# A change to a kernel

A Trainium2 kernel in raw Bass. Each change is traced through the code before it is run; then its result is given, and at the end why.

## The inputs

From the reference program:

~~~python
kernel_name = 'mk_xattn_seq_d2_seqx_r8_ad8e8a'
~~~

The reference program's inputs, by name, type and shape:

~~~text
x: float32 [16, 128, 128]
ctx_1024: float32 [16, 128, 128]
mask_Bx1x1xS2_if1: int32 [16, 1, 1, 128]
mask_Bx1xSxS2_if1: int32 [16, 1, 128, 128]
L0_xattn_sa_wq: float32 [128, 128]
L0_xattn_sa_bq: float32 [128]
L0_xattn_sa_wk: float32 [128, 128]
L0_xattn_sa_bk: float32 [128]
L0_xattn_sa_wv: float32 [128, 128]
L0_xattn_sa_bv: float32 [128]
L0_xattn_sa_wo: float32 [128, 128]
L0_xattn_sa_bo: float32 [128]
L0_xattn_ca_wq: float32 [128, 128]
L0_xattn_ca_bq: float32 [128]
L0_xattn_ca_wk: float32 [128, 128]
L0_xattn_ca_bk: float32 [128]
L0_xattn_ca_wv: float32 [128, 128]
L0_xattn_ca_bv: float32 [128]
L0_xattn_ca_wo: float32 [128, 128]
L0_xattn_ca_bo: float32 [128]
L0_xattn_ffn_w1: float32 [512, 128]
L0_xattn_ffn_b1: float32 [512]
L0_xattn_ffn_w2: float32 [128, 512]
L0_xattn_ffn_b2: float32 [128]
L0_xattn_ln1_g: float32 [128]
L0_xattn_ln1_b: float32 [128]
L0_xattn_ln2_g: float32 [128]
L0_xattn_ln2_b: float32 [128]
L0_xattn_ln3_g: float32 [128]
L0_xattn_ln3_b: float32 [128]
L1_xattn_Wq: float32 [128, 128]
L1_xattn_bq: float32 [128]
L1_xattn_Wk: float32 [128, 128]
L1_xattn_bk: float32 [128]
L1_xattn_Wv: float32 [128, 128]
L1_xattn_bv: float32 [128]
L1_xattn_Wo: float32 [128, 128]
L1_xattn_bo: float32 [128]
L1_xattn_ln_gamma: float32 [128]
L1_xattn_ln_beta: float32 [128]
~~~

## The kernel

This version passes the check below.

~~~python
import concourse.bass as bass
from concourse import mybir
from contextlib import ExitStack
F32 = mybir.dt.float32
BF16 = mybir.dt.bfloat16
I32 = mybir.dt.int32
U32 = mybir.dt.uint32
ALU = mybir.AluOpType
ACT = mybir.ActivationFunctionType
AX = mybir.AxisListType
B, S, D, H, DK, FF = 16, 128, 128, 16, 8, 512
PAIRS = H // 2
LAYERS = 3
GB = 4
GT = GB * S
NG = B // GB
UNITS, GROUPS = LAYERS * B, LAYERS * NG
CH = H // 4
NPROD = 6
Q_PART = [0, 0, 0, 1, 1, 2]
K_PART = [0, 1, 2, 0, 1, 0]
MASK_ROW = 16 * NPROD
MAX_ROW = MASK_ROW + 1
K_SCORES = MAX_ROW
SCALE = float(1.0 / DK ** 0.5)
NEG = -float(2 ** 30)
EPS = 1e-5
STACKS = 3
PROBS = 6
LEAD = 3
WQ, WK, WV, WO, W1, W2 = 0, 3 * D, 6 * D, 9 * D, 12 * D, 12 * D + FF
WCOLS = W2 + FF
VBQ, VBK, VBV, VB1, VG, VB = 0, 3, 6, 9, 13, 16
VCOLS = 19
R_BOSA, R_G, R_B, R_BO = 0, 1, 5, 9
ROWS = 12
BK_S, BK_ST, BK_PV, BK_X, BK_G, BK_Y = 0, 2, 4, 5, 6, 7
def schedule():
    tasks = []
    for g in range(GROUPS):
        s = 4 * g
        tasks += [(s - 8, 2, "K", g), (s - 8, 3, "V", g), (s - 7, 3, "Q", g)]
        if g < NG:
            tasks += [(s - 7, 1, "A", g)]
        else:
            tasks += [(s - 7, 2, "X", g)]
        if g >= 2 * NG:
            tasks += [(s - 9, 0, "FX", g), (s - 9, 1, "H0", g), (s - 9, 2, "H1", g), (s - 9, 3, "H2", g),
                      (s - 8, 0, "H3", g), (s - 8, 1, "F2", g)]
    return sorted(tasks)
def build(nc, x_tok, x_t, ctx_t, mask_k, mask_qk, weights, vectors, rows, k_rows, q_rows, ident_in, out):
    tasks = schedule()
    index = {(kind, g): n for n, (_, _, kind, g) in enumerate(tasks)}
    at = {(slot, step): (kind, g) for slot, step, kind, g in tasks}
    first_slot, last_slot = -8, UNITS + 3
    steps = [(s, i) for s in range(first_slot, last_slot + 1) for i in range(CH)]
    ctx = ExitStack()
    with ctx:
        def sb(name, shape, dt=F32):
            return ctx.enter_context(nc.sbuf_tensor(name, shape, dt))
        def sem(name):
            return ctx.enter_context(nc.semaphore(name))
        w = sb("w", [128, WCOLS])
        vec = sb("vec", [128, VCOLS])
        row = sb("row", [128, ROWS, D])
        ident = sb("ident", [128, 128])
        identb = sb("identb", [128, 128], BF16)
        xt = sb("xt", [128, B * S])
        ct = sb("ct", [128, B * S])
        res = sb("res", [128, B, D])
        norm = sb("norm", [128, B, D])
        rsum = sb("rsum", [128, 2, GB, D])
        stat = sb("stat", [128, GB, 6])
        mv = sb("mv", [128, GB, 2])
        fstat = sb("fstat", [128, GB, 6])
        fmv = sb("fmv", [128, GB, 2])
        rstd = sb("rstd", [128, 2, GB])
        vareps = sb("vareps", [128, 2, GB])
        mhalf = sb("mhalf", [128, GB])
        xg = sb("xg", [128, GT])
        hid = sb("hid", [128, 4, GT])
        qst = [sb(f"qst{n}", [128, PAIRS, GT], BF16) for n in range(STACKS)]
        kst = [sb(f"kst{n}", [128, PAIRS, 2, GT], BF16) for n in range(STACKS)]
        vst = [sb(f"vst{n}", [128, GB, H, 32]) for n in range(STACKS)]
        full = {m: sb(f"full{m}", [128, GT]) for m in "QK"}
        rest = {m: sb(f"rest{m}", [128, GT]) for m in "QK"}
        part = {m: sb(f"part{m}", [128, 3, GT], BF16) for m in "QK"}
        probs = sb("probs", [128, PROBS, 4, S])
        qscale = sb("qscale", [128, GT])
        cscale = sb("cscale", [128, B])
        anyk = sb("anyk", [128, B], BF16)
        anyf = sb("anyf", [128, B])
        mqk = sb("mqk", [128, B, S], BF16)
        mk = sb("mk", [128, B, S], BF16)
        zrow = sb("zrow", [1, GT], BF16)
        negm = sb("negm", [128, LEAD, H])
        nrest = sb("nrest", [128, 2, H])
        nparts = sb("nparts", [128, 2, 3, H], BF16)
        mt = sb("mt", [48, 2, S], BF16)
        o9 = sb("o9", [128, CH, S])
        rec = sb("rec", [128, H])
        onorm = sb("onorm", [128, D])
        onT = sb("onT", [128, S])
        fin = sb("fin", [128, 2, GB, D])
        ps = ctx.enter_context(nc.psum_tensor("ps", [128, 8, 512], F32))
        mqk_in = norm[:, :, :].bitcast(I32)
        mk_in = hid[:, :, :].bitcast(I32).rearrange("p a (b k) -> p (a b) k", k=S)
        ld_w, ld_vec, ld_row, ld_id = sem("ld_w"), sem("ld_vec"), sem("ld_row"), sem("ld_id")
        ld_x, ld_c, ld_res, ld_mqk, ld_mk = sem("ld_x"), sem("ld_c"), sem("ld_res"), sem("ld_mqk"), sem("ld_mk")
        zeroed = [sem(f"zeroed{n}") for n in range(STACKS)]
        ld_rows = [sem(f"ld_rows{n}") for n in range(STACKS)]
        stacked = [sem(f"stacked{n}") for n in range(STACKS)]
        ident_ready, const_ready, masks_ready = sem("ident_ready"), sem("const_ready"), sem("masks_ready")
        mask_step, bias_rows = sem("mask_step"), sem("bias_rows")
        g_ready, g_evac = sem("g_ready"), sem("g_evac")
        s_ready, max_done = sem("s_ready"), sem("max_done")
        nparts_step, nparts_done, mt_ready, mt_evac = sem("nparts_step"), sem("nparts_done"), sem("mt_ready"), sem("mt_evac")
        max_loaded = [sem("max_loaded0"), sem("max_loaded1")]
        st_ready, exp_done, pv_done, o9_evac = sem("st_ready"), sem("exp_done"), sem("pv_done"), sem("o9_evac")
        ox_ready, rec_done, onorm_done, ot_ready, ot_evac = (
            sem("ox_ready"), sem("rec_done"), sem("onorm_done"), sem("ot_ready"), sem("ot_evac"))
        wo_ready, resid_done, stat_done, mv_done = sem("wo_ready"), sem("resid_done"), sem("stat_done"), sem("mv_done")
        fres_done, fstat_done, fmv_done = sem("fres_done"), sem("fstat_done"), sem("fmv_done")
        vareps_done, rstd_done, norm_done, gain_done, res_done = (
            sem("vareps_done"), sem("rstd_done"), sem("norm_done"), sem("gain_done"), sem("res_done"))
        p1 = {m: sem(f"part1_{m}") for m in "QK"}
        r1 = {m: sem(f"rest_{m}") for m in "QK"}
        p2 = {m: sem(f"part2_{m}") for m in "QK"}
        p3 = {m: sem(f"part3_{m}") for m in "QK"}
        fin_ready, stored = sem("fin_ready"), [sem("stored0"), sem("stored1")]
        def dmas_before(g):
            return sum(18 + (1 if mask_dma(o) else 0) for o in range(g % STACKS, g, STACKS))
        def mask_dma(g):
            return NG <= g < 2 * NG or 2 * NG <= g < 2 * NG + STACKS
        def all_stacked(g):
            return 16 * (dmas_before(g) + 18 + (1 if mask_dma(g) else 0))
        def norm_index(layer, g):
            return norm_order.index((layer, g))
        norm_order = []
        for s, i in steps:
            u = s - 3
            if i == 2 and 0 <= u < UNITS and u % 4 == 3:
                norm_order.append((u // B, (u // 4) % NG))
            if i == 3 and at.get((s, 1), ("", 0))[0] == "F2":
                norm_order.append(("F", at[(s, 1)][1] % NG))
        res_order = [(0, g) for g in range(NG)]
        for layer, g in norm_order:
            if layer != 2:
                res_order.append(({0: 1, 1: "F", "F": 2}[layer], g))
        source = {1: 0, 2: "F"}
        block = ctx.enter_context(nc.Block())
        @block.sync
        def _(sp):
            sp.dma_start(xt[:, :], x_t).then_inc(ld_x, 16)
            sp.dma_start(w[:, :], weights).then_inc(ld_w, 16)
            sp.dma_start(vec[:, :], vectors).then_inc(ld_vec, 16)
            sp.dma_start(ident[:, :], ident_in).then_inc(ld_id, 16)
            sp.dma_start(mqk_in, mask_qk.rearrange("b q k -> q b k")).then_inc(ld_mqk, 16)
            for n in range(STACKS):
                sp.wait_ge(zeroed[n], 2)
                sp.dma_start(kst[n][MASK_ROW:128, :, :, :], k_rows).then_inc(ld_rows[n], 16)
                sp.dma_start(qst[n][MASK_ROW:128, :, :], q_rows).then_inc(ld_rows[n], 16)
                if n == 0:
                    sp.dma_start(res[:, :, :], x_tok.rearrange("b t d -> t b d")).then_inc(ld_res, 16)
                    sp.dma_start(row[:, :, :], rows.partition_broadcast(128)).then_inc(ld_row, 16)
                if n == 1:
                    sp.dma_start(ct[:, :], ctx_t).then_inc(ld_c, 16)
                    sp.dma_start(mk_in, mask_k.partition_broadcast(128)).then_inc(ld_mk, 16)
            def stack_free(g):
                if g >= STACKS:
                    sp.wait_ge(st_ready, 4 * CH * (g - STACKS + 1))
                else:
                    sp.wait_ge(ld_rows[g], 32)
            def stack_k(g, c):
                for a in range(2):
                    sp.dma_start(kst[g % STACKS][16 * c + 8 * a:16 * c + 8 * a + 8, :, a, :],
                                 part["K"][64 * a:64 * a + 64, K_PART[c], :]).then_inc(stacked[g % STACKS], 16)
            def stack_q(g, c):
                sp.dma_start(qst[g % STACKS][16 * c:16 * c + 16, :, :],
                             part["Q"][:, Q_PART[c], :]).then_inc(stacked[g % STACKS], 16)
            for s, i in steps:
                if i == 3 and 0 <= s + 2 < UNITS:
                    u = s + 2
                    g, b = u // 4, u % 4
                    sp.wait_ge(mt_evac, u + 1)
                    sp.dma_start(qst[g % STACKS][MAX_ROW:MAX_ROW + 6, :, b * S:(b + 1) * S],
                                 mt[:, u % 2, :]).then_inc(max_loaded[u % 2], 16)
                if (s + 7) % 4 == 0 and i == 3 or (s + 6) % 4 == 0 and i < 3:
                    g, n = ((s + 7) // 4, 0) if i == 3 else ((s + 6) // 4, i + 1)
                    if 0 <= g < GROUPS and n < 3:
                        if n == 0:
                            stack_free(g)
                            sp.wait_ge(p3["K"], g + 1)
                            if mask_dma(g):
                                src = zrow[0:1, :]
                                if g < 2 * NG:
                                    sp.wait_ge(bias_rows, 1)
                                    src = mk[0:1, :, :].rearrange("p b k -> p (b k)")[:, (g % NG) * GT:(g % NG + 1) * GT]
                                sp.dma_start(kst[g % STACKS][MASK_ROW:MASK_ROW + 1, :, :, :].rearrange("o p a t -> o (p a) t"),
                                             src.unsqueeze(1).to_broadcast([1, 2 * PAIRS, GT])).then_inc(stacked[g % STACKS], 16)
                        stack_k(g, 2 * n)
                        stack_k(g, 2 * n + 1)
                if (s + 5) % 4 == 0 and i < 3:
                    g = (s + 5) // 4
                    if 0 <= g < GROUPS:
                        if i == 0:
                            sp.wait_ge(p3["Q"], g + 1)
                        stack_q(g, 2 * i)
                        stack_q(g, 2 * i + 1)
                if i == 3 and 0 <= s - 3 and s - 3 < UNITS and s - 3 >= 2 * B and (s - 3) % 4 == 3:
                    g = (s - 3 - 2 * B) // 4
                    sp.wait_ge(fin_ready, g + 1)
                    sp.dma_start(out[GB * g:GB * g + GB].rearrange("b t d -> t b d"),
                                 fin[:, g % 2, :, :]).then_inc(stored[g % 2], 16)
            sp.wait_ge(stored[0], 16 * (NG // 2))
            sp.wait_ge(stored[1], 16 * (NG // 2))
        @block.tensor
        def _(pe):
            mm = nc.tensor.matmul
            def scores(u, i):
                g, b, n = u // 4, u % 4, CH * u + i
                q, k, tok = qst[g % STACKS], kst[g % STACKS], slice(b * S, (b + 1) * S)
                if b == 0 and i == 0:
                    pe.wait_ge(stacked[g % STACKS], all_stacked(g))
                    if g < STACKS:
                        pe.wait_ge(ld_rows[g], 32)
                if n >= 2:
                    pe.wait_ge(max_done, n - 1)
                bank = ps[:, BK_S + n % 2, :]
                masked = u < B
                if masked:
                    if n == 0:
                        pe.wait_ge(masks_ready, 1)
                        pe.wait_ge(ident_ready, 1)
                    mm(bank.rearrange("p (h k) -> p h k", h=4), identb[:, :],
                       mqk[:, u, :].unsqueeze(1).to_broadcast([128, 4, S]), start=True, stop=False, skip_group_check=True)
                for j in range(2):
                    p = 2 * i + j
                    last = mm(bank[:, 256 * j:256 * j + 256].rearrange("p (a k) -> p a k", a=2), q[0:K_SCORES, p, tok],
                              k[0:K_SCORES, p, :, tok], start=not masked, stop=True, skip_group_check=True)
                last.then_inc(s_ready, 1)
            def shifted_scores(u, i):
                g, b, n = u // 4, u % 4, CH * u + i
                q, k, tok = qst[g % STACKS], kst[g % STACKS], slice(b * S, (b + 1) * S)
                if i == 0:
                    pe.wait_ge(max_loaded[u % 2], 16 * (u // 2 + 1))
                if n >= 2:
                    pe.wait_ge(exp_done, n - 1)
                bank = ps[:, BK_ST + n % 2, :]
                masked = u < B
                if masked:
                    mm(bank.rearrange("p (h q) -> p h q", h=4), mqk[:, u, :],
                       identb[:, :].unsqueeze(1).to_broadcast([128, 4, S]), start=True, stop=False, skip_group_check=True)
                for c in range(4):
                    p, a = 2 * i + c // 2, c % 2
                    last = mm(bank[:, c * S:(c + 1) * S], k[:, p, a, tok], q[:, p, tok],
                              start=not masked, stop=True, skip_group_check=True)
                last.then_inc(st_ready, 1)
            def values(n):
                u, i = n // CH, n % CH
                g, b = u // 4, u % 4
                pe.wait_ge(exp_done, n + 1)
                if i == 0:
                    if b == 0:
                        pe.wait_ge(g_evac, index["V", g] + 1)
                    if u > 0:
                        pe.wait_ge(o9_evac, u)
                    else:
                        pe.wait_ge(const_ready, 1)
                for c in range(4):
                    last = mm(ps[32 * c:32 * c + 32, BK_PV, i * S:(i + 1) * S], vst[g % STACKS][:, b, 4 * i + c, :],
                              probs[:, n % PROBS, c, :], start=True, stop=True, tile_position=(0, 32 * c))
                last.then_inc(pv_done, 1)
            def transposed_rows(source_rows, g, n):
                pe.wait_ge(norm_done, n + 1)
                for b in range(GB):
                    last = nc.tensor.transpose(ps[:, BK_G, b * S:(b + 1) * S], source_rows[:, GB * (g % NG) + b, :], ident[:, :])
                return last
            def group_task(kind, g):
                layer, gg = g // NG, g % NG
                n = index[kind, g]
                if n > 0:
                    pe.wait_ge(g_evac, n)
                bank = ps[:, BK_G, :]
                ctxs = xt if layer == 0 else ct
                tok = slice(gg * GT, (gg + 1) * GT)
                if kind in "KV" and g == NG:
                    pe.wait_ge(ld_c, 16)
                if kind == "A":
                    pe.wait_ge(mask_step, 2)
                    pe.wait_ge(ident_ready, 1)
                    for b in range(GB):
                        last = mm(bank[:, b * S:(b + 1) * S], anyk[:, GB * gg + b:GB * gg + b + 1].to_broadcast([128, 128]),
                                  identb[:, :], start=True, stop=True)
                elif kind == "K":
                    if g == 0:
                        pe.wait_ge(ld_w, 16)
                        pe.wait_ge(ld_x, 16)
                    last = mm(bank, w[:, WK + layer * D:WK + (layer + 1) * D], ctxs[:, tok], start=True, stop=True)
                elif kind == "V":
                    for b in range(GB):
                        last = mm(bank[:, b * D:(b + 1) * D], ctxs[:, (GB * gg + b) * S:(GB * gg + b + 1) * S],
                                  w[:, WV + layer * D:WV + (layer + 1) * D], start=True, stop=True)
                elif kind == "Q":
                    if layer > 0:
                        pe.wait_ge(g_evac, index["X", g] + 1)
                    src = xt[:, tok] if layer == 0 else xg[:, :]
                    last = mm(bank, w[:, WQ + layer * D:WQ + (layer + 1) * D], src, start=True, stop=True)
                elif kind == "X":
                    last = transposed_rows(norm, g, norm_index(source[layer], gg))
                elif kind == "FX":
                    last = transposed_rows(norm, g, norm_index(1, gg))
                elif kind[0] == "H":
                    j = int(kind[1])
                    pe.wait_ge(g_evac, index["FX", g] + 1)
                    last = mm(bank, w[:, W1 + j * 128:W1 + (j + 1) * 128], xg[:, :], start=True, stop=True)
                else:
                    pe.wait_ge(g_evac, index["H3", g] + 1)
                    for b in range(GB):
                        for j in range(4):
                            last = mm(bank[:, b * D:(b + 1) * D], hid[:, j, b * S:(b + 1) * S],
                                      w[:, W2 + j * D:W2 + (j + 1) * D], start=j == 0, stop=j == 3)
                last.then_inc(g_ready, 1)
            for s, i in steps:
                if 0 <= s + LEAD < UNITS:
                    scores(s + LEAD, i)
                if 0 <= s < UNITS:
                    shifted_scores(s, i)
                n = CH * s + i - 2
                if 0 <= n < CH * UNITS:
                    values(n)
                if i == 2 and 0 <= s + 2 < UNITS:
                    u = s + 2
                    pe.wait_ge(nparts_done, u + 1)
                    if u > 3:
                        pe.wait_ge(onorm_done, u - 3)
                    elif u > 0:
                        pe.wait_ge(mt_evac, u)
                    if u == 0:
                        pe.wait_ge(ident_ready, 1)
                    nc.tensor.transpose(ps[0:48, BK_X, 0:S // 2].bitcast(BF16), nparts[:, u % 2, :, :].rearrange("p n h -> p (n h)"),
                                        identb[:, :]).then_inc(mt_ready, 1)
                if i == 3 and 0 <= s - 1 < UNITS:
                    u = s - 1
                    pe.wait_ge(o9_evac, u + 1)
                    pe.wait_ge(mt_evac, min(u + 4, UNITS))
                    if u == 0:
                        pe.wait_ge(ld_id, 16)
                    for j in range(CH):
                        last = nc.tensor.transpose(ps[:, BK_X, j * S:(j + 1) * S], o9[:, j, :], ident[:, :])
                    last.then_inc(ox_ready, 1)
                if i == 1 and 0 <= s - 2 < UNITS:
                    u = s - 2
                    pe.wait_ge(onorm_done, u + 1)
                    if u > 0:
                        pe.wait_ge(resid_done, u)
                    nc.tensor.transpose(ps[:, BK_Y, 0:S], onorm[:, :], ident[:, :]).then_inc(ot_ready, 1)
                if i == 3 and 0 <= s - 2 < UNITS:
                    u = s - 2
                    layer = u // B
                    pe.wait_ge(ot_evac, u + 1)
                    mm(ps[:, BK_Y, S:2 * S], onT[:, :], w[:, WO + layer * D:WO + (layer + 1) * D],
                       start=True, stop=True).then_inc(wo_ready, 1)
                if (s, i) in at:
                    group_task(*at[s, i])
        @block.scalar
        def _(act):
            def evacuate(kind, g):
                layer, gg, n = g // NG, g % NG, index[kind, g]
                bank = ps[:, BK_G, :]
                if kind in ("Q", "F2"):
                    return
                act.wait_ge(g_ready, n + 1)
                if kind == "A":
                    if g > 0:
                        act.wait_ge(g_evac, index["Q", g - 1] + 1)
                    i_ = nc.scalar.activation(qscale[:, :], bank, ACT.Copy, scale=SCALE)
                elif kind == "K":
                    if g == 0:
                        act.wait_ge(ld_vec, 16)
                    else:
                        act.wait_ge(r1["K"], g)
                    i_ = nc.scalar.activation(full["K"][:, :], bank, ACT.Identity, bias=vec[:, VBK + layer:VBK + layer + 1])
                elif kind == "V":
                    if g >= STACKS:
                        act.wait_ge(pv_done, 4 * CH * (g - STACKS + 1))
                    if g == 0:
                        act.wait_ge(const_ready, 1)
                    i_ = nc.scalar.activation(vst[g % STACKS][:, :, :, 0:DK].rearrange("p b h d -> p (b h) d"),
                                              bank.rearrange("p (n d) -> p n d", d=DK), ACT.Copy)
                elif kind in ("X", "FX"):
                    m = 1 if kind == "FX" else (0 if layer == 1 else 2)
                    i_ = nc.scalar.activation(xg[:, :], bank, ACT.Identity, scale=vec[:, VG + m:VG + m + 1],
                                              bias=vec[:, VB + m:VB + m + 1])
                else:
                    j = int(kind[1])
                    i_ = nc.scalar.activation(hid[:, j, :], bank, ACT.Relu, bias=vec[:, VB1 + j:VB1 + j + 1])
                i_.then_inc(g_evac, 1)
            for s, i in steps:
                if i == 2 and 0 <= s - 1 < UNITS:
                    u = s - 1
                    act.wait_ge(pv_done, CH * (u + 1))
                    if u > 0:
                        act.wait_ge(ox_ready, u)
                    nc.scalar.activation(o9[:, :, :].rearrange("p c q -> p (c q)"), ps[:, BK_PV, :], ACT.Copy).then_inc(o9_evac, 1)
                if 0 <= s < UNITS:
                    n = CH * s + i
                    act.wait_ge(st_ready, n + 1)
                    if n >= PROBS:
                        act.wait_ge(pv_done, n - PROBS + 1)
                    nc.scalar.activation(probs[:, n % PROBS, :, :].rearrange("p h q -> p (h q)"),
                                         ps[:, BK_ST + n % 2, :], ACT.Exp).then_inc(exp_done, 1)
                if (s, i) in at:
                    evacuate(*at[s, i])
                if i == 2 and 0 <= s + 2 < UNITS:
                    u = s + 2
                    act.wait_ge(mt_ready, u + 1)
                    if u >= 2:
                        act.wait_ge(max_loaded[u % 2], 16 * (u // 2))
                    nc.scalar.activation(mt[:, u % 2, :], ps[0:48, BK_X, 0:S // 2].bitcast(BF16), ACT.Copy).then_inc(mt_evac, 1)
                if i == 2 and 0 <= s - 2 < UNITS:
                    u = s - 2
                    act.wait_ge(ot_ready, u + 1)
                    if u > 0:
                        act.wait_ge(wo_ready, u)
                    nc.scalar.activation(onT[:, :], ps[:, BK_Y, 0:S], ACT.Identity,
                                         bias=vec[:, VBV + u // B:VBV + u // B + 1]).then_inc(ot_evac, 1)
        @block.vector
        def _(dve):
            v = nc.vector
            v.memset(kst[0][:, :, :, :].rearrange("p n a t -> p (n a t)").bitcast(U32), 0).then_inc(zeroed[0], 1)
            v.memset(qst[0][:, :, :].rearrange("p n t -> p (n t)").bitcast(U32), 0).then_inc(zeroed[0], 1)
            dve.wait_ge(ld_id, 16)
            v.tensor_copy(identb[:, :], ident[:, :]).then_inc(ident_ready, 1)
            dve.wait_ge(ld_mqk, 16)
            v.tensor_scalar(mqk[:, :, :], mqk_in, 0.0, NEG, ALU.is_equal, ALU.mult).then_inc(masks_ready, 1)
            dve.wait_ge(masks_ready, 1)
            v.tensor_reduce(anyf[:, :], mqk[:, :, :], AX.X, ALU.max).then_inc(mask_step, 1)
            dve.wait_ge(mask_step, 1)
            v.tensor_scalar(anyk[:, :], anyf[:, :], 0.0, None, ALU.is_ge).then_inc(mask_step, 1)
            def key_mask():
                dve.wait_ge(ld_mk, 16)
                v.tensor_scalar(mk[:, :, :], mk_in, 0.0, NEG, ALU.is_equal, ALU.mult).then_inc(bias_rows, 1)
                dve.wait_ge(bias_rows, 1)
                dve.wait_ge(mask_step, 2)
                v.tensor_reduce(anyf[:, :], mk[:, :, :], AX.X, ALU.max).then_inc(mask_step, 1)
                dve.wait_ge(mask_step, 3)
                v.tensor_scalar(cscale[:, :], anyf[:, :], 0.0, SCALE, ALU.is_ge, ALU.mult).then_inc(mask_step, 1)
            def normalize(n, sums, stats, group):
                dve.wait_ge(rstd_done, n + 1)
                for b in range(GB):
                    last = v.tensor_scalar(norm[:, GB * group + b, :], sums[:, b, :], stats[:, b, 0:1],
                                           rstd[:, n % 2, b:b + 1], ALU.subtract, ALU.mult)
                last.then_inc(norm_done, 1)
            def first_part(m, g):
                if m == "K":
                    dve.wait_ge(g_evac, index["K", g] + 1)
                else:
                    dve.wait_ge(g_evac, index["Q", g] + 1)
                if g > 0:
                    dve.wait_ge(stacked[(g - 1) % STACKS], all_stacked(g - 1))
                v.tensor_copy(part[m][:, 0, :], full[m][:, :]).then_inc(p1[m], 1)
            def second_part(m, g):
                dve.wait_ge(r1[m], g + 1)
                v.tensor_copy(part[m][:, 1, :], rest[m][:, :]).then_inc(p2[m], 1)
            for s, i in steps:
                if 0 <= s + LEAD < UNITS:
                    u = s + LEAD
                    n = CH * u + i
                    dve.wait_ge(s_ready, n + 1)
                    if i == 0 and u >= LEAD:
                        dve.wait_ge(nparts_done, u - LEAD + 1)
                    v.tensor_reduce(negm[:, u % LEAD, 4 * i:4 * i + 4], ps[:, BK_S + n % 2, :].rearrange("p (h k) -> p h k", h=4),
                                    AX.X, ALU.max, negate=True).then_inc(max_done, 1)
                if i == 0 and 0 <= s - 2 < UNITS:
                    u = s - 2
                    view = ps[:, BK_X, :].rearrange("p (h e) -> p h e", e=32)
                    dve.wait_ge(ox_ready, u + 1)
                    v.reciprocal(rec[:, :].unsqueeze(2), view[:, :, DK:DK + 1]).then_inc(rec_done, 1)
                    dve.wait_ge(rec_done, u + 1)
                    if u > 0:
                        dve.wait_ge(ot_ready, u)
                    v.tensor_tensor(onorm[:, :].rearrange("p (h d) -> p h d", d=DK), view[:, :, 0:DK],
                                    rec[:, :].unsqueeze(2).to_broadcast([128, H, DK]), ALU.mult).then_inc(onorm_done, 1)
                if i == 0 and 0 <= s - 3 < UNITS:
                    u = s - 3
                    g, b = u // 4, u % 4
                    dve.wait_ge(wo_ready, u + 1)
                    if b == 0:
                        dve.wait_ge(res_done, res_order.index((u // B, g % NG)) + 1)
                    v.tensor_tensor(rsum[:, 0, b, :], ps[:, BK_Y, S:2 * S], res[:, GB * (g % NG) + b, :], ALU.add)\
                        .then_inc(resid_done, 1)
                    dve.wait_ge(resid_done, u + 1)
                    v.bn_stats(stat[:, b, :], rsum[:, 0, b, :]).then_inc(stat_done, 1)
                    dve.wait_ge(stat_done, u + 1)
                    v.bn_aggr(mv[:, b, :], stat[:, b, :]).then_inc(mv_done, 1)
                if i == 2 and 0 <= s - 3 < UNITS and (s - 3) % 4 == 3:
                    u = s - 3
                    layer, gg = u // B, (u // 4) % NG
                    dve.wait_ge(mv_done, u + 1)
                    if layer == 0 and gg == 0:
                        dve.wait_ge(masks_ready, 1)
                    if layer > 0:
                        before = ("F" if layer == 2 else layer - 1, gg)
                        dve.wait_ge(gain_done, norm_order.index(before) + 2)
                    normalize(norm_index(layer, gg), rsum[:, 0, :, :], mv, gg)
                kind, g = at.get((s, i), ("", 0))
                if kind == "Q":
                    layer = g // NG
                    dve.wait_ge(g_ready, index["Q", g] + 1)
                    if g > 0:
                        dve.wait_ge(r1["Q"], g)
                    bank = ps[:, BK_G, :]
                    bias = vec[:, VBQ + layer:VBQ + layer + 1]
                    if g == 0:
                        dve.wait_ge(ld_vec, 16)
                    if layer == 0:
                        dve.wait_ge(g_evac, index["A", g] + 1)
                        i_ = v.scalar_tensor_tensor(full["Q"][:, :], bank, bias, qscale[:, :], ALU.add, ALU.mult)
                    elif layer == 1:
                        if g == NG:
                            dve.wait_ge(mask_step, 4)
                        i_ = v.scalar_tensor_tensor(
                            full["Q"][:, :].rearrange("p (b t) -> p b t", b=GB), bank.rearrange("p (b t) -> p b t", b=GB), bias,
                            cscale[:, GB * (g % NG):GB * (g % NG) + GB].unsqueeze(2).to_broadcast([128, GB, S]), ALU.add, ALU.mult)
                    else:
                        i_ = v.tensor_scalar(full["Q"][:, :], bank, bias, SCALE, ALU.add, ALU.mult)
                    i_.then_inc(g_evac, 1)
                if kind == "F2":
                    gg, n = g % NG, g - 2 * NG
                    dve.wait_ge(g_ready, index["F2", g] + 1)
                    dve.wait_ge(res_done, res_order.index(("F", gg)) + 1)
                    v.tensor_tensor(rsum[:, 1, :, :].rearrange("p b d -> p (b d)"), ps[:, BK_G, :],
                                    res[:, GB * gg:GB * gg + GB, :].rearrange("p b d -> p (b d)"), ALU.add).then_inc(g_evac, 1)
                    dve.wait_ge(g_evac, index["F2", g] + 1)
                    for b in range(GB):
                        last = v.bn_stats(fstat[:, b, :], rsum[:, 1, b, :])
                    last.then_inc(fstat_done, 1)
                    dve.wait_ge(fstat_done, n + 1)
                    for b in range(GB):
                        last = v.bn_aggr(fmv[:, b, :], fstat[:, b, :])
                    last.then_inc(fmv_done, 1)
                if i == 3 and at.get((s, 1), ("", 0))[0] == "F2":
                    g = at[s, 1][1]
                    dve.wait_ge(gain_done, norm_index(1, g % NG) + 2)
                    dve.wait_ge(fmv_done, g - 2 * NG + 1)
                    normalize(norm_index("F", g % NG), rsum[:, 1, :, :], fmv, g % NG)
                for m, slot, step, do in (("K", 8, 3, first_part), ("K", 7, 1, second_part),
                                          ("Q", 6, 0, first_part), ("Q", 6, 2, second_part)):
                    if i == step and (s + slot) % 4 == 0 and 0 <= (s + slot) // 4 < GROUPS:
                        do(m, (s + slot) // 4)
                if s == -1 and i == 0:
                    key_mask()
        @block.gpsimd
        def _(pool):
            gp = nc.gpsimd
            for n in range(STACKS):
                last = gp.memset(vst[n][:, :, :, DK:32].rearrange("p b h d -> p (b h) d"), 1.0)
                if n == 0:
                    gp.memset(mhalf[:, :], -0.5)
                    gp.memset(zrow[:, :], 0.0)
                if n > 0:
                    gp.memset(kst[n][:, :, :, :].rearrange("p n a t -> p (n a t)").bitcast(U32), 0).then_inc(zeroed[n], 1)
                    gp.memset(qst[n][:, :, :].rearrange("p n t -> p (n t)").bitcast(U32), 0).then_inc(zeroed[n], 1)
            last.then_inc(const_ready, 1)
            def gain_row(j):
                return row[:, R_G + j, :].unsqueeze(1).to_broadcast([128, GB, D])
            def offset_row(j):
                return row[:, R_B + j, :].unsqueeze(1).to_broadcast([128, GB, D])
            pool.wait_ge(ld_row, 16)
            for j in range(3):
                last = gp.tensor_tensor(row[:, R_B + j, :], row[:, R_B + j, :], row[:, R_BO + j, :], ALU.add)
            last.then_inc(gain_done, 1)
            pool.wait_ge(ld_res, 16)
            for g in range(NG):
                gp.tensor_tensor(res[:, GB * g:GB * g + GB, :], res[:, GB * g:GB * g + GB, :],
                                 row[:, R_BOSA, :].unsqueeze(1).to_broadcast([128, GB, D]), ALU.add).then_inc(res_done, 1)
            def deviation(n, stats):
                if n > 1:
                    pool.wait_ge(norm_done, n - 1)
                gp.tensor_scalar(vareps[:, n % 2, :].unsqueeze(2), stats[:, :, 1:2], EPS, None, ALU.add).then_inc(vareps_done, 1)
                pool.wait_ge(vareps_done, n + 1)
                gp.tensor_tensor(rstd[:, n % 2, :], vareps[:, n % 2, :], mhalf[:, :], ALU.pow).then_inc(rstd_done, 1)
            def affine(n, layer, gg):
                j = {0: 0, 1: 1, "F": 2, 2: 3}[layer]
                pool.wait_ge(norm_done, n + 1)
                if layer == 2:
                    dst = fin[:, gg % 2, :, :]
                    if gg >= 2:
                        pool.wait_ge(stored[gg % 2], 16 * (gg // 2))
                else:
                    dst = res[:, GB * gg:GB * gg + GB, :]
                gp.tensor_tensor(dst, norm[:, GB * gg:GB * gg + GB, :], gain_row(j), ALU.mult).then_inc(gain_done, 1)
                pool.wait_ge(gain_done, n + 2)
                gp.tensor_tensor(dst, dst, offset_row(j), ALU.add).then_inc(fin_ready if layer == 2 else res_done, 1)
            for s, i in steps:
                if i == 0 and 0 <= s + 2 < UNITS:
                    u = s + 2
                    heads = negm[:, u % LEAD, :].rearrange("p (n a) -> p a n", a=2)
                    left = nrest[:, u % 2, :].rearrange("p (a n) -> p a n", a=2)
                    pt = [nparts[:, u % 2, n, :].rearrange("p (a n) -> p a n", a=2) for n in range(3)]
                    pool.wait_ge(max_done, CH * (u + 1))
                    if u > 1:
                        pool.wait_ge(mt_ready, u - 1)
                    gp.tensor_copy(pt[0], heads).then_inc(nparts_step, 1)
                    pool.wait_ge(nparts_step, 3 * u + 1)
                    gp.tensor_tensor(left, heads, pt[0], ALU.subtract).then_inc(nparts_step, 1)
                    pool.wait_ge(nparts_step, 3 * u + 2)
                    gp.tensor_copy(pt[1], left).then_inc(nparts_step, 1)
                    pool.wait_ge(nparts_step, 3 * u + 3)
                    gp.tensor_tensor(pt[2], left, pt[1], ALU.subtract).then_inc(nparts_done, 1)
                if i == 0 and 0 <= s - 3 < UNITS and (s - 3) % 4 == 3:
                    u = s - 3
                    pool.wait_ge(mv_done, u + 1)
                    deviation(norm_index(u // B, (u // 4) % NG), mv)
                if i == 1 and at.get((s, 1), ("", 0))[0] == "F2":
                    g = at[s, 1][1]
                    pool.wait_ge(fmv_done, g - 2 * NG + 1)
                    deviation(norm_index("F", g % NG), fmv)
                if i == 2 and 0 <= s - 3 < UNITS and (s - 3) % 4 == 3:
                    u = s - 3
                    affine(norm_index(u // B, (u // 4) % NG), u // B, (u // 4) % NG)
                if i == 3 and at.get((s, 1), ("", 0))[0] == "F2":
                    g = at[s, 1][1]
                    affine(norm_index("F", g % NG), "F", g % NG)
                for m, slot, step in (("K", 8, 3), ("Q", 6, 0)):
                    if i == step and (s + slot) % 4 == 0 and 0 <= (s + slot) // 4 < GROUPS:
                        g = (s + slot) // 4
                        pool.wait_ge(p1[m], g + 1)
                        if g > 0:
                            pool.wait_ge(p2[m], g)
                            pool.wait_ge(p3[m], g)
                        gp.tensor_tensor(rest[m][:, :], full[m][:, :], part[m][:, 0, :], ALU.subtract).then_inc(r1[m], 1)
                for m, slot, step in (("K", 7, 1), ("Q", 6, 2)):
                    if i == step and (s + slot) % 4 == 0 and 0 <= (s + slot) // 4 < GROUPS:
                        g = (s + slot) // 4
                        pool.wait_ge(p2[m], g + 1)
                        gp.tensor_tensor(part[m][:, 2, :], rest[m][:, :], part[m][:, 1, :], ALU.subtract).then_inc(p3[m], 1)
def kernel(**inputs):
    import ml_dtypes as _ml
    import numpy as _np
    import concourse.bacc as _bacc
    from concourse import mybir as _mybir
    from concourse.bass_utils import run_bass_kernel_spmd as _run
    a = {k: _np.asarray(v) for k, v in inputs.items()}
    def to_rows(wt):
        return wt.reshape(PAIRS, 2, DK, D).transpose(3, 1, 2, 0).reshape(D, D)
    def to_col(bias):
        return bias.reshape(PAIRS, 2, DK).transpose(1, 2, 0).reshape(D, 1)
    att = [("L0_xattn_sa_w", "L0_xattn_sa_b"), ("L0_xattn_ca_w", "L0_xattn_ca_b"), ("L1_xattn_W", "L1_xattn_b")]
    weights = _np.concatenate(
        [to_rows(a[wn + "q"]) for wn, _ in att] + [to_rows(a[wn + "k"]) for wn, _ in att]
        + [a[wn + "v"].T for wn, _ in att] + [a[wn + "o"].T for wn, _ in att]
        + [a["L0_xattn_ffn_w1"].T]
        + [a["L0_xattn_ffn_w2"].T.reshape(4, 128, D).transpose(1, 0, 2).reshape(128, FF)], axis=1)
    vectors = _np.concatenate(
        [to_col(a[bn + "q"]) for _, bn in att] + [to_col(a[bn + "k"]) for _, bn in att]
        + [a[bn + "v"].reshape(D, 1) for _, bn in att]
        + [a["L0_xattn_ffn_b1"].reshape(4, 128).T]
        + [a[f"L0_xattn_ln{n}_g"].reshape(D, 1) for n in (1, 2, 3)]
        + [a[f"L0_xattn_ln{n}_b"].reshape(D, 1) for n in (1, 2, 3)], axis=1)
    rows = _np.stack(
        [a["L0_xattn_sa_bo"]] + [a[f"L0_xattn_ln{n}_g"] for n in (1, 2, 3)] + [a["L1_xattn_ln_gamma"]]
        + [a[f"L0_xattn_ln{n}_b"] for n in (1, 2, 3)] + [a["L1_xattn_ln_beta"]]
        + [a["L0_xattn_ca_bo"], a["L0_xattn_ffn_b2"], a["L1_xattn_bo"]])
    k_rows = _np.zeros((32, PAIRS, 2, GT), _ml.bfloat16)
    for n in range(3):
        for h in range(2):
            k_rows[1 + 2 * n + h, :, h, :] = 1
    q_rows = _np.zeros((32, PAIRS, GT), _ml.bfloat16)
    q_rows[0] = 1
    arrays = {
        "x_tok": a["x"], "x_t": a["x"].transpose(2, 0, 1).reshape(D, B * S),
        "ctx_t": a["ctx_1024"].transpose(2, 0, 1).reshape(D, B * S),
        "mask_k": a["mask_Bx1x1xS2_if1"].reshape(B, S), "mask_qk": a["mask_Bx1xSxS2_if1"].reshape(B, S, S),
        "weights": weights, "vectors": vectors, "rows": rows, "k_rows": k_rows, "q_rows": q_rows,
        "ident": _np.eye(128, dtype=_np.float32),
    }
    arrays = {k: _np.ascontiguousarray(v) for k, v in arrays.items()}
    nc = _bacc.Bacc("TRN2", target_bir_lowering=False, num_devices=1)
    args = [nc.dram_tensor("in_" + k, v.shape, _mybir.dt.from_np(v.dtype), kind="ExternalInput").ap() for k, v in arrays.items()]
    args.append(nc.dram_tensor("out_0", (B, S, D), _mybir.dt.float32, kind="ExternalOutput").ap())
    build(nc, *args)
    r = _run(nc, [{"in_" + k: v for k, v in arrays.items()}], core_ids=[0])
    return r.results[0]["out_0"]
~~~

## The check

Each version is built for the chip and then run in the instruction-level simulator with its race detector on. The run must end, and the outputs must be finite and agree with the reference within bounds. A version can fail by a data race, a semaphore race, a deadlock, NaN or inf, wrong values, a read of memory that it has not written, or a refusal by the build. The simulator fills memory that was never written with NaN and refuses most reads of bytes that still belong to an earlier tile.

## Change 1, to the kernel above

~~~diff
--- before.py
+++ after.py
@@ -52,6 +52,7 @@
     tasks = schedule()
     index = {(kind, g): n for n, (_, _, kind, g) in enumerate(tasks)}
     at = {(slot, step): (kind, g) for slot, step, kind, g in tasks}
+    emptied = {(slot + step // 3, (step + 1) % 4): task for (slot, step), task in at.items()}
     first_slot, last_slot = -8, UNITS + 3
     steps = [(s, i) for s in range(first_slot, last_slot + 1) for i in range(CH)]
     ctx = ExitStack()
@@ -141,8 +142,8 @@
             u = s - 3
             if i == 2 and 0 <= u < UNITS and u % 4 == 3:
                 norm_order.append((u // B, (u // 4) % NG))
-            if i == 3 and at.get((s, 1), ("", 0))[0] == "F2":
-                norm_order.append(("F", at[(s, 1)][1] % NG))
+            if i == 0 and at.get((s - 1, 1), ("", 0))[0] == "F2":
+                norm_order.append(("F", at[s - 1, 1][1] % NG))
         res_order = [(0, g) for g in range(NG)]
         for layer, g in norm_order:
             if layer != 2:
@@ -410,8 +411,8 @@
                         act.wait_ge(pv_done, n - PROBS + 1)
                     nc.scalar.activation(probs[:, n % PROBS, :, :].rearrange("p h q -> p (h q)"),
                                          ps[:, BK_ST + n % 2, :], ACT.Exp).then_inc(exp_done, 1)
-                if (s, i) in at:
-                    evacuate(*at[s, i])
+                if (s, i) in emptied:
+                    evacuate(*emptied[s, i])
                 if i == 2 and 0 <= s + 2 < UNITS:
                     u = s + 2
                     act.wait_ge(mt_ready, u + 1)
@@ -472,26 +473,30 @@
                         dve.wait_ge(nparts_done, u - LEAD + 1)
                     v.tensor_reduce(negm[:, u % LEAD, 4 * i:4 * i + 4], ps[:, BK_S + n % 2, :].rearrange("p (h k) -> p h k", h=4),
                                     AX.X, ALU.max, negate=True).then_inc(max_done, 1)
-                if i == 0 and 0 <= s - 2 < UNITS:
-                    u = s - 2
-                    view = ps[:, BK_X, :].rearrange("p (h e) -> p h e", e=32)
-                    dve.wait_ge(ox_ready, u + 1)
-                    v.reciprocal(rec[:, :].unsqueeze(2), view[:, :, DK:DK + 1]).then_inc(rec_done, 1)
-                    dve.wait_ge(rec_done, u + 1)
-                    if u > 0:
-                        dve.wait_ge(ot_ready, u)
-                    v.tensor_tensor(onorm[:, :].rearrange("p (h d) -> p h d", d=DK), view[:, :, 0:DK],
-                                    rec[:, :].unsqueeze(2).to_broadcast([128, H, DK]), ALU.mult).then_inc(onorm_done, 1)
-                if i == 0 and 0 <= s - 3 < UNITS:
-                    u = s - 3
+                u, un = s - 3, s - 2
+                if i == 0 and 0 <= u < UNITS:
                     g, b = u // 4, u % 4
                     dve.wait_ge(wo_ready, u + 1)
                     if b == 0:
                         dve.wait_ge(res_done, res_order.index((u // B, g % NG)) + 1)
+                        if g > 0:
+                            dve.wait_ge(norm_done, norm_index((g - 1) // NG, (g - 1) % NG) + 1)
                     v.tensor_tensor(rsum[:, 0, b, :], ps[:, BK_Y, S:2 * S], res[:, GB * (g % NG) + b, :], ALU.add)\
                         .then_inc(resid_done, 1)
+                if i == 0 and 0 <= un < UNITS:
+                    view = ps[:, BK_X, :].rearrange("p (h e) -> p h e", e=32)
+                    dve.wait_ge(ox_ready, un + 1)
+                    v.reciprocal(rec[:, :].unsqueeze(2), view[:, :, DK:DK + 1]).then_inc(rec_done, 1)
+                if i == 0 and 0 <= u < UNITS:
                     dve.wait_ge(resid_done, u + 1)
                     v.bn_stats(stat[:, b, :], rsum[:, 0, b, :]).then_inc(stat_done, 1)
+                if i == 0 and 0 <= un < UNITS:
+                    dve.wait_ge(rec_done, un + 1)
+                    if un > 0:
+                        dve.wait_ge(ot_ready, un)
+                    v.tensor_tensor(onorm[:, :].rearrange("p (h d) -> p h d", d=DK), view[:, :, 0:DK],
+                                    rec[:, :].unsqueeze(2).to_broadcast([128, H, DK]), ALU.mult).then_inc(onorm_done, 1)
+                if i == 0 and 0 <= u < UNITS:
                     dve.wait_ge(stat_done, u + 1)
                     v.bn_aggr(mv[:, b, :], stat[:, b, :]).then_inc(mv_done, 1)
                 if i == 2 and 0 <= s - 3 < UNITS and (s - 3) % 4 == 3:
@@ -504,7 +509,7 @@
                         before = ("F" if layer == 2 else layer - 1, gg)
                         dve.wait_ge(gain_done, norm_order.index(before) + 2)
                     normalize(norm_index(layer, gg), rsum[:, 0, :, :], mv, gg)
-                kind, g = at.get((s, i), ("", 0))
+                kind, g = emptied.get((s, i), ("", 0))
                 if kind == "Q":
                     layer = g // NG
                     dve.wait_ge(g_ready, index["Q", g] + 1)
@@ -540,13 +545,13 @@
                     for b in range(GB):
                         last = v.bn_aggr(fmv[:, b, :], fstat[:, b, :])
                     last.then_inc(fmv_done, 1)
-                if i == 3 and at.get((s, 1), ("", 0))[0] == "F2":
-                    g = at[s, 1][1]
+                if i == 0 and at.get((s - 1, 1), ("", 0))[0] == "F2":
+                    g = at[s - 1, 1][1]
                     dve.wait_ge(gain_done, norm_index(1, g % NG) + 2)
                     dve.wait_ge(fmv_done, g - 2 * NG + 1)
                     normalize(norm_index("F", g % NG), rsum[:, 1, :, :], fmv, g % NG)
-                for m, slot, step, do in (("K", 8, 3, first_part), ("K", 7, 1, second_part),
-                                          ("Q", 6, 0, first_part), ("Q", 6, 2, second_part)):
+                for m, slot, step, do in (("K", 7, 0, first_part), ("K", 7, 2, second_part),
+                                          ("Q", 6, 1, first_part), ("Q", 6, 3, second_part)):
                     if i == step and (s + slot) % 4 == 0 and 0 <= (s + slot) // 4 < GROUPS:
                         do(m, (s + slot) // 4)
                 if s == -1 and i == 0:
@@ -613,17 +618,17 @@
                     u = s - 3
                     pool.wait_ge(mv_done, u + 1)
                     deviation(norm_index(u // B, (u // 4) % NG), mv)
-                if i == 1 and at.get((s, 1), ("", 0))[0] == "F2":
+                if i == 2 and at.get((s, 1), ("", 0))[0] == "F2":
                     g = at[s, 1][1]
                     pool.wait_ge(fmv_done, g - 2 * NG + 1)
                     deviation(norm_index("F", g % NG), fmv)
                 if i == 2 and 0 <= s - 3 < UNITS and (s - 3) % 4 == 3:
                     u = s - 3
                     affine(norm_index(u // B, (u // 4) % NG), u // B, (u // 4) % NG)
-                if i == 3 and at.get((s, 1), ("", 0))[0] == "F2":
-                    g = at[s, 1][1]
+                if i == 0 and at.get((s - 1, 1), ("", 0))[0] == "F2":
+                    g = at[s - 1, 1][1]
                     affine(norm_index("F", g % NG), "F", g % NG)
-                for m, slot, step in (("K", 8, 3), ("Q", 6, 0)):
+                for m, slot, step in (("K", 7, 0), ("Q", 6, 1)):
                     if i == step and (s + slot) % 4 == 0 and 0 <= (s + slot) // 4 < GROUPS:
                         g = (s + slot) // 4
                         pool.wait_ge(p1[m], g + 1)
@@ -631,7 +636,7 @@
                             pool.wait_ge(p2[m], g)
                             pool.wait_ge(p3[m], g)
                         gp.tensor_tensor(rest[m][:, :], full[m][:, :], part[m][:, 0, :], ALU.subtract).then_inc(r1[m], 1)
-                for m, slot, step in (("K", 7, 1), ("Q", 6, 2)):
+                for m, slot, step in (("K", 7, 2), ("Q", 6, 3)):
                     if i == step and (s + slot) % 4 == 0 and 0 <= (s + slot) // 4 < GROUPS:
                         g = (s + slot) // 4
                         pool.wait_ge(p2[m], g + 1)
~~~

### Trace

1. Hunks in order.
 - `emptied` maps each group task to the step after its PE step: step 0→1, 1→2, 2→3, 3→(slot+1, 0).
 - `norm_order` lists an "F" entry at (s, 0) with F2 at (s-1, 1), formerly at (s, 3).
 - ACT evacuates BK_G by `emptied`.
 - DVE's (s, 0) block is interleaved: residual add, reciprocal, `bn_stats`, onorm, `bn_aggr`. It gains a wait on `norm_done`.
 - DVE's Q and F2 evacuations follow `emptied`. F normalize moves to the next slot's step 0.
 - K first/second part move to (4g-7, 0)/(4g-7, 2), and Q first/second part to (4g-6, 1)/(4g-6, 3).
 - Pool: F deviation at step 2, F affine at (s, 0) of the next slot. The rest and third-part subtractions follow the new K and Q steps.

2. Is `emptied` complete and free of collisions? The key is a shift by one in flattened steps, so distinct keys stay distinct. First: K0 at (-8,2) goes to (-8,3). Last: Q11 at (37,3) goes to (38,0). Both lie in -8..51. Order is kept, so `g_evac` counts still match `index`.

3. Can PE and ACT block each other on BK_G? PE's task n waits `pe.wait_ge(g_evac, n)`. Tightest case: F2's operand H3 at (24,0), F2 at (24,1). H3 is evacuated by ACT at (24,1) after the Exp of that step, which needs `st_ready` for (24,1). PE issues `shifted_scores(24,1)` before `group_task`, so ACT proceeds.
 - At step 2, ACT's o9 copy needs `pv_done` 4s, from `values(4s-1)` at PE (s,1). Evacuation stands before the mt copy.
 - At step 3, PE's waits on `o9_evac`, `mt_evac` and `ot_evac` are met by ACT step 2, before ACT's step-3 evacuation.
 - H2 at (23,3) then H3 at (24,0): ACT evacuates H2 at (24,0) after Exp(24,0), whose matmuls precede H3.

4. Can PE and DVE block each other? F2 of g=8 is on PE at (24,1) and DVE at (24,2). K8 on PE (24,2) waits for it. DVE first needs only `s_ready` of scores(27,2), which PE issues ahead of K8; PE's `nparts_done` wait at (24,2) is met by Pool at (24,0). F2's `res_done` wait names affine(1,0), at Pool (22,2). Q8: PE (25,3), DVE (26,0); the (26,0) work ahead of it needs `ox_ready` and `wo_ready`, issued earlier in PE (25,3), and scores(29,0). No cycle.

5. Does the K/Q split chain still reach SP? For g=8: K evac ACT (24,3), first part DVE (25,0), rest Pool (25,0), second part (25,2), third (25,2), SP waits `p3["K"]` at (25,3). Q: evac (26,0), first (26,1), rest (26,1), second and third (26,3), SP at (27,0). Scores of unit 32 start at PE (29,0) behind `all_stacked(8)`. For g=0: K evac (-8,3), first part (-7,0), SP (-7,3); Q stack at (-5,0), scores(0,0) at (-3,0). SP's mt DMA at (26,3) precedes the `p3["Q"]` wait, and the one at (27,3) serves PE (29,0). Each producer sits earlier.

6. Buffers with the delayed evacuation. `full["K"]` is overwritten only after `act.wait_ge(r1["K"], g)`, and `full["Q"]` after `r1["Q"]`. `rest` waits on `p2`, `p3`. `part` waits `all_stacked(g-1)`; group g+2, sharing that semaphore, cannot stack before its own K third part, so that count is not mixed. `xg` and `hid` rewrites follow PE readers through `g_ready`, since matmuls complete in program order. V into `vst[g%3]` waits `pv_done` 16(g-2): for g=8, 96, whose values(95) is at PE (24,1), before ACT (25,0). `qscale` waits for Q of g-1.

7. The DVE interleave and its names. `g, b` are set in the first `0 <= u < UNITS` block; `bn_stats` and `bn_aggr` use the same condition, and nothing between rebinds `b`. At s=2 only the `un` blocks run (un=0). At s=3, u=0 and un=1. At s=50, u=47 alone runs.

8. Does moving the residual up lose an order? It formerly followed waits on `rec_done`, which came after the previous normalize. It writes `rsum[:, 0, b, :]`, which normalize of g-1 read. For g=1: normalize at (6,2), residual at (7,0). The new line `dve.wait_ge(norm_done, norm_index((g - 1) // NG, (g - 1) % NG) + 1)` waits for 1. For g=6 at (27,0) it names (1,1), at (26,2), already issued on DVE; never a future increment. That wait also covers `mv`: normalize waited `rstd_done`, hence Pool's read of `mv` is finished. `stat` readers are closed by `mv_done` before normalize.

9. `rec` and `onorm`. Reciprocal of un rewrites `rec`, read by onorm of un-1. `ox_ready` un+1 comes from PE (un+1, 3), after PE waited `onorm_done` un at (un+1, 1), so the old read has ended. The read of the new `rec` waits `rec_done`; the `onorm` write waits `ot_ready`.

10. PSUM banks. BK_Y: the add waits `wo_ready`. The next transpose waits `resid_done` and `onorm_done`, and ACT reads only after that transpose. BK_X: PE's mt transpose at (s,2) waits `onorm_done` s-1, which is unit s-2 from DVE (s,0); ACT reads follow it, and `ox` waits for `mt_evac`. BK_G has one user at a time. Moving the add ahead opens no overlap.

11. Norm counters. F0: deviation (24,2), normalize and affine (25,0); main (1,1): deviation (26,0), normalize and affine (26,2). `norm_order` has (1,0) at 22, F0 at 25, (1,1) at 26: the same sequence on all engines. `gain_done` for index n reaches n+2. FX of g=8 reads `norm` at (23,0), and its chain through F2 ends before F0 overwrites it. X8 at PE (25,2) waits `norm_done` of F0, issued by DVE at (25,0). Pool (25,0) runs affine F then K rest; DVE runs F normalize then K first part, so the two agree.

12. F buffers: F2 of gg=1 at (28,2) rewrites `rsum[:, 1]` and `fmv`, read by F0 at (25,0). DVE's wait at (27,0) on `norm_done` for (1,1), a later index than F0, closes it.

13. No operand shape, dtype or engine changes, and values are unchanged. The riskiest new access is the early residual write into `rsum`, closed by the added `norm_done` wait. No cycle, uncovered hazard or counter mismatch was found; the forecast is a pass.

Verdict before the run: it passes the check (chance of passing: 93 in 100).

### Result

The version passed the check.

## Why change 1 passed

A near version failed with a data race:

~~~text
RaceCondition: Single-core race (core 0)
WRITE(rsum) without proper synchronization with prior op READ(rsum) which is DVE instruction #90, but this WRITE is only synchronized with DVE instructions through #89.
Prior Instruction I-5542 : DVE TensorScalarPtr wait:S[rstd_done]>=1 out=[dt.float32@norm_set:[[2048, 128], [1, 128]]] in=[dt.float32@rsum_set:[[1024, 128], [1, 128]], dt.float32@mv_set:[[8, 128], [1, 1]], dt.float32@rstd_set:[[8, 128], [1, 1]]] op0=AluOpType.subtract reverse0=False op1=AluOpType.mult reverse1=False apply_transpose=False is_tensor_scalar_addr=False is_scalar_tensor_tensor=False is_tensor_tensor_scan=False negate_second_output=False 
[cut]
~~~

From that version to this one:

~~~diff
--- before.py
+++ after.py
@@ -480,4 +480,6 @@
                     if b == 0:
                         dve.wait_ge(res_done, res_order.index((u // B, g % NG)) + 1)
+                        if g > 0:
+                            dve.wait_ge(norm_done, norm_index((g - 1) // NG, (g - 1) % NG) + 1)
                     v.tensor_tensor(rsum[:, 0, b, :], ps[:, BK_Y, S:2 * S], res[:, GB * (g % NG) + b, :], ALU.add)\
                         .then_inc(resid_done, 1)
~~~

The easiest place to break is `rsum`. The change moves the residual add ahead of the reciprocal. In the passing kernel the add stood behind `dve.wait_ge(rec_done, u + 1)`, met by a DVE instruction issued after the previous group's normalize. In the new order nothing ahead of the add at (7,0) reaches that far: `wo_ready` for unit 4 traces back to onorm at (6,0), before normalize at (6,2).

The near version lacks only the two added lines. Its message names `WRITE(rsum)` against `READ(rsum)`, DVE #90, a `TensorScalarPtr` with `wait:S[rstd_done]>=1`. That is the first subtraction of the first normalize. The write is ordered only through #89. By the code's order that is the max reduction of unit 9, step 2, issued at (6,2) just before normalize: `s_ready` for scores(10,0), which PE issues after waiting for `max_done` 39, covers it. The writer is not printed; likely it is the residual add of group 1, unit 4.

In this version `dve.wait_ge(norm_done, norm_index((g - 1) // NG, (g - 1) % NG) + 1)` waits for 1 there, which the last of the four subtractions posts. It runs at `b == 0`, so the adds for b = 1 to 3 follow it.

The deciding rule comes from the message: a same-engine overwrite, as on DVE here, needs a wait or an explicit drain covering the earlier read; issue order alone is not accepted. The simulator pass settles nothing about the chip.

The trace in hindsight. The forecast was right. Step 8 decided it: it noted that the add lost the order given by `rec_done`, placed normalize at (6,2) and the add at (7,0), and closed the gap with the added wait for 1. The near version's message confirms that this gap is real. The recounted slots, the 96 in step 6 and the norm order 22, 25, 26 hold. The pass settles, for the simulator, the doubts over cycles in steps 3 to 5 and over the F buffers in step 12. No step rested on left-out lines.

To carry over. When a write on an engine is moved ahead of other instructions of that engine, list the waits it used to follow and check that a remaining wait still covers the last earlier read of the same buffer, even where that read is on the same engine.
